# A change to a kernel

A Trainium2 kernel in raw Bass. Each change is traced through the code before it is run; then its result is given, and at the end why.

## The inputs

From the reference program:

~~~python
kernel_name = 'mk_perceiver_d1_seqx_r2_49ff15'
~~~

The reference program's inputs, by name, type and shape:

~~~text
x: float32 [1, 512, 512]
ctx_768: float32 [1, 8192, 384]
L0_xattn_Wq: float32 [512, 1024]
L0_xattn_Wk: float32 [384, 1024]
L0_xattn_Wv: float32 [384, 1024]
L0_xattn_Wo: float32 [1024, 512]
L0_xattn_bo: float32 [512]
L0_attn_Wq: float32 [512, 512]
L0_attn_Wk: float32 [512, 512]
L0_attn_Wv: float32 [512, 512]
L0_attn_Wo: float32 [512, 512]
L0_ffn_router_w: float32 [512, 8]
L0_ffn_w_in: float32 [8, 512, 512]
L0_ffn_b_in: float32 [8, 512]
L0_ffn_w_out: float32 [8, 512, 512]
L0_ffn_b_out: float32 [8, 512]
~~~

## The kernel

This version passes the check below. Parts that the changes do not touch are left out, as marked.

~~~python
import math
from contextlib import ExitStack
import concourse.bass as bass
import numpy as np
from concourse import mybir
F32 = mybir.dt.float32
F16 = mybir.dt.float16
ALU = mybir.AluOpType
ACT = mybir.ActivationFunctionType
X_AXIS = mybir.AxisListType.X
P = 128
D = 512
T = 512
QT = T // P
DT = D // P
EPS = 1e-5
NKEY = 8192
CTX = 384
CT = CTX // P
HX = 16
DH = 64
PAIRS = HX // 2
CHUNK = 2048
NCHUNK = NKEY // CHUNK
KB = CHUNK // P
DUOS = KB // 2
STEPS = 2 * DUOS
KT = CHUNK // 512
VW = 2 * DH + 1
CTX_SCALE = 16.0
W_SCALE = 256.0
KV_SCALE = 16.0
Q_SCALE = 16.0
P_SCALE = 256.0
M_UNIT = 64.0
KV_EVAC = KV_SCALE / (CTX_SCALE * W_SCALE)
EXP_SCALE = 1.0 / (Q_SCALE * KV_SCALE * math.sqrt(DH))
HS = 16
DS = D // HS
E = 8
# ... lines 41 to 70 stand in the diff
    for t in range(QT):
        i = nc.vector.bn_stats(stats[:, t, :], x[:, t, :])
    i.then_inc(ln_step, 1)
    dve.wait_ge(ln_step, 1)
    for t in range(QT):
        i = nc.vector.bn_aggr(mv[:, t, :], stats[:, t, :])
    i.then_inc(ln_step, 1)
    dve.wait_ge(ln_step, 2)
    nc.vector.tensor_scalar(rs[:, 0, :], mv[:, :, 1], EPS, None, ALU.add).then_inc(ln_step, 1)
    dve.wait_ge(root, 1)
    nc.vector.reciprocal(rs[:, 2, :], rs[:, 1, :]).then_inc(ln_step, 1)
    dve.wait_ge(ln_step, 4)
    nc.vector.tensor_tensor(rs[:, 3, :], rs[:, 2, :], rs[:, 2, :], ALU.mult).then_inc(ln_step, 1)
    dve.wait_ge(ln_step, 5)
    nc.vector.tensor_tensor(rs[:, 4, :], rs[:, 3, :], rs[:, 0, :], ALU.mult).then_inc(ln_step, 1)
    dve.wait_ge(ln_step, 6)
    nc.vector.tensor_scalar(rs[:, 5, :], rs[:, 4, :], -0.5, 1.5, ALU.mult, ALU.add).then_inc(ln_step, 1)
    dve.wait_ge(ln_step, 7)
    nc.vector.tensor_tensor(rs[:, 6, :], rs[:, 5, :], rs[:, 2, :], ALU.mult).then_inc(ln_step, 1)
    dve.wait_ge(ln_step, 8)
    for t in range(QT):
        i = nc.vector.tensor_scalar(xn[:, t, :], x[:, t, :], mv[:, t, 0:1], rs[:, 6, t:t + 1],
                                    ALU.subtract, ALU.mult)
# ... lines 94 to 96 left out
def prologue(nc, a, dram, keep):
    with ExitStack() as ctx:
        sb = lambda name, shape, dt=F32: ctx.enter_context(nc.sbuf_tensor(name, shape, dt))
        sem = lambda name: ctx.enter_context(nc.semaphore(name))
# ... lines 101 to 105 left out
        xnT = sb("xnT", [P, DT, T])
        wq = sb("wq", [P, DT, HX * DH])
        qout = sb("qout", [P, 2, T])
# ... lines 109 to 120 left out
        with nc.Block() as block:
            @block.sync
            def _(sp):
                sp.dma_start(x[:], a["x"][0].rearrange("(t p) d -> p t d", p=P)).then_inc(x_loaded, 16)
                sp.dma_start(wq[:], a["L0_xattn_Wq"].rearrange("(k p) n -> p k n", p=P)).then_inc(wq_loaded, 16)
                for n in range(NPIECE):
                    if n >= 2:
                        sp.wait_ge(ctx_lo, n - 1)
                    sp.dma_start(raw[:, n % 2], a["ctxT"].rearrange("(k p) n -> p k n", p=P)[
                        :, :, n * PIECE:(n + 1) * PIECE]).then_inc(raw_loaded[n % 2], 16)
            @block.gpsimd
            def _(pool):
# ... lines 133 to 135 left out
                for m in (keep.ident, keep.ident16):
                    nc.gpsimd.affine_select(out=m[:], in_=m[:], compare_op=ALU.not_equal, fill=1.0, base=0,
                                            pattern=[[-1, P]], channel_multiplier=1).then_inc(ident_set, 1)
            @block.scalar
            def _(act):
                act.wait_ge(ln_step, LN_VAR)
                nc.scalar.activation(rs[:, 1, :], rs[:, 0, :], ACT.Sqrt).then_inc(root, 1)
                for n in range(NPIECE):
                    act.wait_ge(raw_loaded[n % 2], 16 * (n // 2 + 1))
                    nc.scalar.activation(keep.ctx[:, 0, :, n * PIECE:(n + 1) * PIECE], raw[:, n % 2], ACT.Copy,
                                         scale=CTX_SCALE).then_inc(ctx_hi, 1)
                for n in range(PAIRS):
# ... lines 148 to 150 left out
                    nc.scalar.activation(qout[:, n % 2, :], ps[n % 4][:], ACT.Copy).then_inc(q_out, 1)
                    act.wait_ge(q_out, n + 1)
                    act.dma_start(dram.q[n], qout[:, n % 2, :]).then_inc(q_stored[n % 2], 16)
                for s in q_stored:
                    act.wait_ge(s, 16 * PAIRS // 2)
            @block.vector
            def _(dve):
# ... lines 158 to 162 left out
                for n in range(NPIECE):
                    dve.wait_ge(ctx_hi, n + 1)
                    nc.vector.scalar_tensor_tensor(
                        out=keep.ctx[:, 1, :, n * PIECE:(n + 1) * PIECE], in0=raw[:, n % 2], scalar=CTX_SCALE,
                        in1=keep.ctx[:, 0, :, n * PIECE:(n + 1) * PIECE], op0=ALU.mult,
                        op1=ALU.subtract).then_inc(ctx_lo, 1)
            @block.tensor
            def _(pe):
# ... lines 171 to 179 left out
                for n in range(PAIRS):
# ... lines 181 to 186 left out
def cross_attention(nc, a, dram, keep):
    with ExitStack() as ctx:
        sb = lambda name, shape, dt=F32: ctx.enter_context(nc.sbuf_tensor(name, shape, dt))
        sem = lambda name: ctx.enter_context(nc.semaphore(name))
        C = keep.ctx
        SA = sb("sa", [P, 2, 2, CHUNK], F16)
        SB = sb("sb", [P, 2, 2, CHUNK], F16)
        VT = sb("vt", [P, 2, KB, 2, VW], F16)
        QA = sb("qa", [P, 2, 2, T], F16)
        MB = sb("mb", [P, 2, 2, T], F16)
        w_raw = sb("w_raw", [P, 2, CT, P])
        w_hl = sb("w_hl", [P, 2, 2, CT, P], F16)
        q_raw = sb("q_raw", [P, T])
        p32 = sb("p32", [P, 2, 1024])
        ph = sb("ph", [P, RING, 1024], F16)
        pl = sb("pl", [P, RING, 1024], F16)
        acc = sb("acc", [P, 2, 2, 2, DH + 1])
        out = sb("out", [P, QT, 2, DH])
        rec = sb("rec", [P, 2, 2, 2])
        cmx = sb("cmx", [P, 2, QT, KT])
        cm = sb("cm", [P, 2, QT])
        m16 = sb("m16", [P, 2, 2, QT], F16)
        md = sb("md", [P, 2, QT])
        corr = sb("corr", [P, 2, 2, QT])
        ln_p = sb("ln_p", [P, 1])
        spair = [ctx.enter_context(nc.psum_tensor(f"scores{i}", [P, 2, 512], F32)) for i in range(2)]
        work = [ctx.enter_context(nc.psum_tensor(f"work{i}", [P, 512], F32)) for i in range(2)]
        O = ctx.enter_context(nc.psum_tensor("pv", [P, 2, 512], F32))
        O_view = O[:, :, 0:2 * VW].rearrange("p b (t n) -> p b t n", n=VW)
        scores_ready, exp_done, ph_ready = sem("scores_ready"), sem("exp_done"), sem("ph_ready")
        pl_ready, av_done, o_free = sem("pl_ready"), sem("av_done"), sem("o_free")
# ... lines 218 to 238 stand in the diff
                def load_w(p):
                    for n, w in enumerate(("wk_pairs", "wv_pairs")):
                        sp.dma_start(w_raw[:, n].rearrange("p k n -> p (k n)"),
                                     a[w][one_of(p)].rearrange("a p n -> (a p) n")).then_inc(w_loaded, 16)
                def load_q(p):
# ... lines 244 to 250 stand in the diff
                    sp.wait_ge(out_norm, p + 1)
                    sp.dma_start(dram.o[one_of(p)].rearrange("a p n -> (a p) n"),
                                 out[:].rearrange("p t h d -> p (t h d)")).then_inc(out_stored, 16)
                sp.sem_inc(out_stored, HEAD)
                load_w(0)
                load_q(0)
                with sp.Fori(0, PAIRS - 1) as p:
                    pair(p, False)
                pair(PAIRS - 1, True)
                sp.wait_ge(out_stored, 16 * PAIRS + HEAD)
            @block.gpsimd
            def _(pool):
                nc.gpsimd.memset(ln_p[:], math.log(P_SCALE)).then_inc(consts_set, 1)
                nc.gpsimd.memset(VT[:, :, :, :, DH:DH + 1], 1.0).then_inc(consts_set, 1)
                pool.wait_ge(consts_set, 2)
# ... lines 266 to 286 stand in the diff
                                                         w_hl[:, 1, w, k, :],
                                                         start=(k == 0 and (x, w) == (0, 0)),
# ... lines 289 to 296 stand in the diff
                        h = job[1]
                        pe.wait_ge(m_ready, 2 * item + h + 1)
                        for q in range(QT):
# ... lines 300 to 372 stand in the diff
                        for rows in (slice(0, DH), slice(DH, P)):
# ... lines 374 to 445 stand in the diff
                        rows = slice(h * DH, (h + 1) * DH)
# ... lines 447 to 455 stand in the diff
                        nc.vector.tensor_scalar(m16[:, par, h, :], cm[:, h, :], 1.0 / M_UNIT, None,
                                                ALU.mult).then_inc(m_ready, 1)
                        return
                    nc.vector.scalar_tensor_tensor(out=m16[:, par, h, :], in0=cm[:, h, :], scalar=1.0 / M_UNIT,
                                                   in1=m16[:, 1 - par, h, :], op0=ALU.mult,
                                                   op1=ALU.max).then_inc(m_ready, 1)
# ... lines 462 to 502 stand in the diff
                    if c == 0:
# ... lines 504 to 510 stand in the diff
                                scalar=corr[:, par, h, q:q + 1], in1=O_view[:, q // 2, q % 2, 0:DH + 1],
                                op0=ALU.mult, op1=ALU.add)
                    i.then_inc(o_part, 1)
                    dve.wait_ge(o_part, unit + 1)
                    for b in range(2):
# ... lines 516 to 561 stand in the diff
    angle = np.concatenate([angle, angle], axis=-1).T
    turn = np.zeros((P, P), np.float32)
    for n in range(P):
        d = n % DS
        if d < DS // 2:
            turn[n + DS // 2, n] = -1.0
        else:
            turn[n - DS // 2, n] = 1.0
    tile4 = lambda t: np.ascontiguousarray(np.tile(t, (P // DS, 1)).astype(np.float32))
    return tile4(np.cos(angle)), tile4(np.sin(angle)), turn
def self_attention(nc, a, dram, keep, x):
    with ExitStack() as ctx:
        sb = lambda name, shape, dt=F32: ctx.enter_context(nc.sbuf_tensor(name, shape, dt))
        sem = lambda name: ctx.enter_context(nc.semaphore(name))
        ident = keep.ident
        big = sb("big", [P, PAIRS, T])
        o_all = sb("o_all", [P, PAIRS, QT, P])
        wo_x = sb("wo_x", [P, PAIRS, D])
        bo = sb("bo", [P, D])
        xn = sb("xn_t", [P, QT, D])
        xT = sb("xT", [P, DT, T])
        w_at = {n: sb(f"w_{n}", [P, DT, D]) for n in ("Wq", "Wk", "Wv", "Wo")}
        cos, sin, turn, causal = sb("cos", [P, T]), sb("sin", [P, T]), sb("turn", [P, P]), sb("causal", [P, P])
        qk = sb("qk", [P, 2 * DT, T])
        v = sb("v", [P, QT, D])
        r0, r1, r2 = sb("r0", [P, T]), sb("r1", [P, T]), sb("r2", [P, T])
        pr = sb("pr", [P, 2, QT, T])
        pT = sb("pT", [P, 2, QT, T])
# ... lines 590 to 593 left out
        bank = [ctx.enter_context(nc.psum_tensor(f"bank{i}", [P, 512], F32)) for i in range(8)]
# ... lines 595 to 608 left out
        with nc.Block() as block:
            @block.sync
            def _(sp):
                for t in range(QT):
                    sp.dma_start(o_all[:, :, t, :], dram.o.rearrange("a p (t n) -> p a t n", t=QT)[:, :, t, :]
                                 ).then_inc(loaded["o"], 16)
                sp.dma_start(wo_x[:], a["L0_xattn_Wo"].rearrange("(k p) n -> p k n", p=P)).then_inc(loaded["wo_x"], 16)
                sp.dma_start(x[:], a["x"][0].rearrange("(t p) d -> p t d", p=P)).then_inc(loaded["x"], 16)
                sp.dma_start(bo[:], a["L0_xattn_bo"].rearrange("(o n) -> o n", o=1).broadcast_to([P, D])
                             ).then_inc(loaded["bo"], 16)
                for n in ("Wq", "Wk", "Wv", "Wo"):
                    sp.dma_start(w_at[n][:], a[f"attn_{n}T"].rearrange("(k p) n -> p k n", p=P)).then_inc(loaded[n], 16)
                for t, n in ((cos, "rope_cos"), (sin, "rope_sin"), (turn, "rope_turn"), (causal, "causal")):
                    sp.dma_start(t[:], a[n]).then_inc(loaded["rope"], 16)
            @block.tensor
            def _(pe):
                pe.wait_ge(loaded["o"], 16 * QT)
                for n in range(PAIRS):
                    if n >= 4:
                        pe.wait_ge(o_turned_out, n - 3)
                    for t in range(QT):
                        i = nc.tensor.transpose(bank[n % 4][:, t * P:(t + 1) * P], o_all[:, n, t, :], ident[:])
                    i.then_inc(o_turned, 1)
                pe.wait_ge(loaded["wo_x"], 16)
                pe.wait_ge(o_turned_out, PAIRS)
                for t in range(QT):
                    for k in range(PAIRS):
                        i = nc.tensor.matmul(bank[4 + t][:], oT[:, k, t * P:(t + 1) * P], wo_x[:, k, :],
                                             start=(k == 0), stop=(k == PAIRS - 1))
                    i.then_inc(y_ready, 1)
                pe.wait_ge(ln_step, LN_DONE)
                for d in range(DT):
                    for t in range(QT):
                        i = nc.tensor.transpose(bank[d][:, t * P:(t + 1) * P], xn[:, t, d * P:(d + 1) * P], ident[:])
                    i.then_inc(x_turned, 1)
                pe.wait_ge(x_turned_out, DT)
                for n in range(2 * DT):
# ... lines 646 to 651 left out
                    for k in range(DT):
                        i = nc.tensor.matmul(bank[4 + n % 4][:], w_at[name][:, k, m * P:(m + 1) * P], xT[:, k, :],
# ... lines 654 to 709 left out
            def _(act):
                act.wait_ge(ln_step, LN_VAR)
                nc.scalar.activation(rs[:, 1, :], rs[:, 0, :], ACT.Sqrt).then_inc(root, 1)
                for n in range(2 * DT):
                    act.wait_ge(proj, n + 1)
                    nc.scalar.activation(qk[:, n, :], bank[4 + n % 4][:], ACT.Copy).then_inc(proj_out, 1)
                for t in range(QT):
                    act.wait_ge(v_ready, t + 1)
                    nc.scalar.activation(v[:, t, :], bank[4 + t][:], ACT.Copy).then_inc(v_out, 1)
# ... lines 719 to 729 left out
                for n in range(HS):
# ... lines 731 to 737 left out
                    if n % 4 == 3:
                        act.wait_ge(av_ready, n // 4 + 1)
                        nc.scalar.activation(oT[:, n // 4, :], bank[6 + n // 4 % 2][:], ACT.Copy).then_inc(av_out, 1)
            @block.vector
            def _(dve):
                for n in range(PAIRS):
                    dve.wait_ge(o_turned, n + 1)
                    nc.vector.tensor_copy(oT[:, n, :], bank[n % 4][:]).then_inc(o_turned_out, 1)
# ... lines 746 to 751 left out
                for t in range(QT):
                    dve.wait_ge(y_ready, t + 1)
                    nc.vector.tensor_tensor(x[:, t, :], x[:, t, :], bank[4 + t][:], ALU.add).then_inc(x1_ready, 1)
                dve.wait_ge(x1_ready, 1 + QT)
                layer_norm_rows(nc, dve, x, xn, stats, mv, rs, ln_step, root)
                for d in range(DT):
                    dve.wait_ge(x_turned, d + 1)
                    nc.vector.tensor_copy(xT[:, d, :], bank[d][:]).then_inc(x_turned_out, 1)
                for n in range(2 * DT):
# ... lines 761 to 763 left out
                    nc.vector.tensor_tensor(r0[:], bank[n % 4][:], sin[:], ALU.mult).then_inc(rope_step, 1)
                    nc.vector.tensor_tensor(r1[:], qk[:, n, :], cos[:], ALU.mult).then_inc(rope_step, 1)
                    dve.wait_ge(rope_step, 2 * n + 2)
                    nc.vector.tensor_tensor(qk[:, n, :], r0[:], r1[:], ALU.add).then_inc(rope_done, 1)
                def soft(n):
# ... lines 769 to 780 left out
                    nc.vector.tensor_scalar(nb[:, n, :], mx[:, n, :], -1.0 / math.sqrt(DS), None,
                                            ALU.mult).then_inc(s_bias, 1)
# ... lines 783 to 795 left out
                for t in range(QT):
                    dve.wait_ge(z_ready, t + 1)
                    nc.vector.tensor_tensor(x[:, t, :], x[:, t, :], bank[t][:], ALU.add).then_inc(x2_ready, 1)
                dve.wait_ge(x2_ready, QT)
def experts(nc, a, keep, out, x):
    with ExitStack() as ctx:
        sb = lambda name, shape, dt=F32: ctx.enter_context(nc.sbuf_tensor(name, shape, dt))
        sem = lambda name: ctx.enter_context(nc.semaphore(name))
# ... lines 804 to 829 left out
        with nc.Block() as block:
            @block.sync
            def _(sp):
                def load(e, b, wait):
                    if wait:
                        sp.wait_ge(up_ready, HT * (e - 1))
                    sp.dma_start(w_in[:, b], a["L0_ffn_w_in"][one_of(e)].rearrange("e (k p) n -> p (e k) n", p=P)
                                 ).then_inc(in_loaded[b], 16)
                    if wait:
                        sp.wait_ge(down_ready, QT * (e - 1))
                    sp.dma_start(w_out[:, b], a["L0_ffn_w_out"][one_of(e)].rearrange("e (k p) n -> p (e k) n", p=P)
                                 ).then_inc(out_loaded[b], 16)
                for t, s in ((router, a["L0_ffn_router_w"].rearrange("(k p) n -> p k n", p=P)),
                             (b_in, a["b_in_columns"]), (b_out, a["L0_ffn_b_out"])):
                    sp.dma_start(t[:], s).then_inc(small_loaded, 16)
# ... lines 845 to 849 left out
                sp.wait_ge(down_out, QT * (E + 1))
                sp.dma_start(out[0].rearrange("(t p) d -> p t d", p=P), x[:]).then_inc(stored, 16)
                sp.wait_ge(stored, 16)
            @block.tensor
            def _(pe):
# ... lines 855 to 907 left out
            def _(act):
# ... lines 909 to 930 left out
            def _(dve):
# ... lines 932 to 941 left out
                nc.vector.tensor_scalar(lneg[:], lmax[:], -1.0, None, ALU.mult).then_inc(lg_step, 1)
# ... lines 943 to 959 left out
                nc.vector.tensor_tensor(gate[:], probs[:], left[:], ALU.subtract).then_inc(gates_ready, 1)
# ... lines 961 to 965 left out
                def add(e, column):
                    for t in range(QT):
                        dve.wait_ge(down_ready, QT * e + t + 1)
                        dve.wait_ge(down_out, QT * e + t + 1)
                        nc.vector.scalar_tensor_tensor(out=x[:, t, :], in0=down[t][:], scalar=gate[:, t, column],
                                                       in1=x[:, t, :], op0=ALU.mult, op1=ALU.add).then_inc(down_out, 1)
# ... lines 972 to 975 left out
def build(nc, a, out):
# ... lines 977 to 979 left out
    with ExitStack() as ctx:
        keep.ident = ctx.enter_context(nc.sbuf_tensor("ident", [P, P], F32))
        keep.ident16 = ctx.enter_context(nc.sbuf_tensor("ident16", [P, P], F16))
        with nc.sbuf_tensor("ctx_halves", [P, 2, CT, NKEY], F16) as keep.ctx:
# ... lines 984 to 1013 left out
~~~

## The check

Each version is built for the chip and then run in the instruction-level simulator with its race detector on. The run must end, and the outputs must be finite and agree with the reference within bounds. A version can fail by a data race, a semaphore race, a deadlock, NaN or inf, wrong values, a read of memory that it has not written, or a refusal by the build. The simulator fills memory that was never written with NaN and refuses most reads of bytes that still belong to an earlier tile.

## Change 1, to the kernel above

~~~diff
--- before.py
+++ after.py
@@ -41,30 +41,40 @@
 H = 512
 RING = 4
 HEAD = 4
+PSTEPS = NCHUNK * STEPS
+KV_KEYS = 256
+KV_JOBS = CHUNK // KV_KEYS
+LAG = 2
 def job_plan():
-    maxes = [[("M", h, q, k) for q in range(QT) for k in range(KT)] for h in range(2)]
-    a, b = maxes
-    steps = [[("K", k)] for k in range(KT)]
-    for v, n in zip(range(KT), (2, 2, 2, 1)):
-        steps.append([("V", v)] + [a.pop(0) for _ in range(n)])
-        if v < KT - 1:
-            steps.append([a.pop(0) for _ in range(3)])
-    steps[-1] += [b.pop(0)]
-    steps.append([b.pop(0) for _ in range(3)])
-    steps.append([("R", 0)] + [b.pop(0) for _ in range(2)])
-    steps += [[b.pop(0) for _ in range(3)] for _ in range(2)]
-    steps.append([b.pop(0) for _ in range(4)])
-    assert not a and not b and len(steps) == STEPS
+    steps = [[] for _ in range(STEPS)]
+    for t in range(KT):
+        for n in range(2):
+            steps[4 * t + n].append((("K", 2 * t + n), False))
+            steps[4 * t + 2 + n].append((("V", 2 * t + n), False))
+        at = [4 * t + 2, 4 * t + 2, 4 * t + 3, 4 * t + 3] if t < KT - 1 else [4 * t + 2] * 4
+        for q in range(QT):
+            steps[at[q]].append((("M", 0, q, t), False))
+        for q in range(QT):
+            s = 4 * t + 4 + q // 2
+            steps[s % STEPS].append((("M", 1, q, t), s >= STEPS))
+    steps[STEPS - 1].append((("R", 0), False))
+    steps[2].append((("R", 1), True))
+    for s in steps:
+        s.sort(key=lambda j: not j[1])
+        kv = [j for j in s if j[0][0] in "KV"]
+        rest = [j for j in s if j[0][0] not in "KV"]
+        s[:] = rest[:1] + kv + rest[1:]
     return steps
 PLAN = job_plan()
-JOBS = sum(map(len, PLAN)) + 1
-JOB_AT = {}
-for _step in PLAN:
-    for _job in _step:
-        JOB_AT[_job] = len(JOB_AT)
-JOB_AT[("R", 1)] = JOBS - 1
+JOBS = sum(map(len, PLAN))
+EARLY = [job for step in PLAN for job, late in step if not late]
+LATE = JOBS - len(EARLY)
+NUMBER = {job: n for n, (job, late) in enumerate(j for step in PLAN for j in step)}
+FIRST_NUMBER = {job: LATE + n for n, job in enumerate(EARLY)}
+KV_ORDER = {job: n for n, job in enumerate(j for j in EARLY if j[0] in "KV")}
 LAST_MAX = [("M", h, QT - 1, KT - 1) for h in range(2)]
-W_SPLIT_STEP = 12
+WK_STEP = STEPS - 2
+assert JOBS % 2 == 0
 def one_of(n):
     return slice(n, n + 1) if isinstance(n, int) else bass.ds(n, 1)
 def layer_norm_rows(nc, dve, x, xn, stats, mv, rs, ln_step, root):
@@ -218,21 +228,36 @@
         job_filled, job_free, out_stored = sem("job_filled"), sem("job_free"), sem("out_stored")
         hi_ready, corr_ready = sem("hi_ready"), sem("corr_ready")
         cm_ready, m_ready, md_ready = sem("cm_ready"), sem("m_ready"), sem("md_ready")
-        w_loaded, w_hi, w_split = sem("w_loaded"), sem("w_hi"), sem("w_split")
+        w_loaded, w_hi, w_split = sem("w_loaded"), [sem("wk_hi"), sem("wv_hi")], [sem("wk_split"), sem("wv_split")]
         q_loaded, q_hi, q_set = sem("q_loaded"), sem("q_hi"), sem("q_set")
         o_part, out_rec, out_norm = sem("o_part"), sem("out_rec"), sem("out_norm")
         consts_set = sem("consts_set")
         def after(n):
             return n + 1 + HEAD
-        def k_rows(h):
-            return (slice(0, DH), slice(DH, P)) if h == 0 else (slice(DH, P), slice(0, DH))
-        def chunk_steps(p, last):
-            for c in range(NCHUNK):
-                for d in range(STEPS):
-                    none = last and c == NCHUNK - 1
-                    yield c, d, p * NCHUNK + c, None if none else (c + 1) % NCHUNK
-        def corr_count(item_pair, c, h):
-            return (item_pair * (NCHUNK - 1) + c - 1) * 2 + h + 1
+        def early(item, job):
+            return item * JOBS + NUMBER[job]
+        def where(p, s, last):
+            c, d = divmod(s % PSTEPS, STEPS)
+            pair = p + s // PSTEPS
+            return pair, c, d, pair * NCHUNK + c, None if last and c == NCHUNK - 1 else (c + 1) % NCHUNK
+        def corr_count(pair, c, h):
+            return (pair * (NCHUNK - 1) + c - 1) * 2 + h + 1
+        def jobs_of(p, s, last):
+            pair, c, d, item, nxt = where(p, s, last)
+            for job, late in PLAN[d]:
+                if late:
+                    yield (item + 1) * JOBS + NUMBER[job], job, pair, item, c
+                elif nxt is not None:
+                    yield (item + 1) * JOBS + NUMBER[job], job, (pair + 1 if nxt == 0 else pair), item + 1, nxt
+        def run_pairs(eng, step, finish):
+            for s in range(LAG):
+                step(0, s, False)
+            with eng.Fori(0, PAIRS - 1) as p:
+                for s in range(LAG, PSTEPS + LAG):
+                    step(p, s, False)
+            for s in range(LAG, PSTEPS):
+                step(PAIRS - 1, s, True)
+            finish()
         with nc.Block() as block:
             @block.sync
             def _(sp):
@@ -244,7 +269,8 @@
                     sp.dma_start(q_raw[:], dram.q[one_of(p)].rearrange("a p n -> (a p) n")).then_inc(q_loaded, 16)
                 def pair(p, last):
                     if not last:
-                        sp.wait_ge(w_split, p + 1)
+                        for s in w_split:
+                            sp.wait_ge(s, p + 1)
                         load_w(p + 1)
                         sp.wait_ge(q_set, 2 * p + 2)
                         load_q(p + 1)
@@ -266,21 +292,19 @@
                 nc.gpsimd.memset(SB[DH:DH + 1], M_UNIT).then_inc(consts_set, 1)
             @block.tensor
             def _(pe):
-                def job(item, c, job):
-                    n = JOB_AT[job]
-                    W = work[n % 2]
-                    par = c % 2
-                    pe.wait_ge(job_free, after(item * JOBS + n - 2))
+                def fill(n, bank, job, item, c, k_done):
+                    W, par = work[bank], c % 2
+                    pe.wait_ge(job_free, after(n - 2))
                     if job[0] == "K":
-                        keys = slice(c * CHUNK + job[1] * 512, c * CHUNK + (job[1] + 1) * 512)
+                        keys = slice(c * CHUNK + job[1] * KV_KEYS, c * CHUNK + (job[1] + 1) * KV_KEYS)
                         for k in range(CT):
                             for w, x in [(0, 0), (0, 1), (1, 0)]:
-                                i = nc.tensor.matmul(W[:], w_hl[:, 0, w, k, :], C[:, x, k, keys],
+                                i = nc.tensor.matmul(W[:, 0:KV_KEYS], w_hl[:, 0, w, k, :], C[:, x, k, keys],
                                                      start=(k == 0 and (w, x) == (0, 0)),
                                                      stop=(k == CT - 1 and (w, x) == (1, 0)))
                     elif job[0] == "V":
-                        for b in range(4):
-                            k0 = c * CHUNK + (job[1] * 4 + b) * P
+                        for b in range(KV_KEYS // P):
+                            k0 = c * CHUNK + job[1] * KV_KEYS + b * P
                             for k in range(CT):
                                 for x, w in [(0, 0), (0, 1), (1, 0)]:
                                     i = nc.tensor.matmul(W[:, b * P:(b + 1) * P], C[:, x, k, k0:k0 + P],
@@ -289,8 +313,8 @@
                                                          stop=(k == CT - 1 and (x, w) == (1, 0)))
                     elif job[0] == "M":
                         _, h, q, kt = job
-                        if (q, kt) == (0, 0):
-                            pe.wait_ge(job_free, after(item * JOBS + JOB_AT[("K", KT - 1)]))
+                        if h == 0 and q == 0:
+                            pe.wait_ge(job_free, after(k_done(("K", 2 * kt + 1))))
                         i = nc.tensor.matmul(W[:], QA[:, par, h, q * P:(q + 1) * P],
                                              SA[:, par, h, kt * 512:(kt + 1) * 512], start=True, stop=True)
                     else:
@@ -300,73 +324,86 @@
                             i = nc.tensor.matmul(W[0:1, q * P:(q + 1) * P], m16[:, par, h, q:q + 1],
                                                  keep.ident16[:], start=True, stop=True)
                     i.then_inc(job_filled, 1)
-                def scores(item, c, d):
+                def scores(item, c, d, b):
                     g = item * STEPS + d
                     h, par = d // DUOS, c % 2
-                    if d % DUOS == 0:
-                        pe.wait_ge(job_free, after(item * JOBS + JOB_AT[("R", h)]))
-                    pe.wait_ge(exp_done, after(g - 2))
-                    for b in range(2):
-                        kb = (d % DUOS) * 2 + b
-                        nc.tensor.matmul(spair[d % 2][:, b, :], SA[:, par, h, kb * P:(kb + 1) * P],
-                                         QA[:, par, h, :], start=True, stop=False)
-                        i = nc.tensor.matmul(spair[d % 2][:, b, :], SB[0:DH + 1, par, h, kb * P:(kb + 1) * P],
-                                             MB[0:DH + 1, par, h, :], start=False, stop=True)
-                    i.then_inc(scores_ready, 1)
-                def weigh(item, c, d):
+                    if b == 0:
+                        if d == 0:
+                            pe.wait_ge(job_free, after(early(item, ("R", 0))))
+                        if d == DUOS:
+                            pe.wait_ge(job_free, after(early(item + 1, ("R", 1))))
+                        pe.wait_ge(exp_done, after(g - 2))
+                    kb = (d % DUOS) * 2 + b
+                    nc.tensor.matmul(spair[d % 2][:, b, :], SA[:, par, h, kb * P:(kb + 1) * P],
+                                     QA[:, par, h, :], start=True, stop=False)
+                    i = nc.tensor.matmul(spair[d % 2][:, b, :], SB[0:DH + 1, par, h, kb * P:(kb + 1) * P],
+                                         MB[0:DH + 1, par, h, :], start=False, stop=True)
+                    if b == 1:
+                        i.then_inc(scores_ready, 1)
+                def weigh(item, c, d, b):
                     g = item * STEPS + d
                     h, par, at = d // DUOS, c % 2, d % RING
-                    if d % DUOS == 0:
-                        pe.wait_ge(o_free, after(2 * item + h - 1))
-                    pe.wait_ge(pl_ready, after(g))
-                    for b in range(2):
-                        kb = (d % DUOS) * 2 + b
-                        for q in range(QT):
-                            o = (q % 2) * VW
-                            cols = slice(b * T + q * P, b * T + (q + 1) * P)
-                            nc.tensor.matmul(O[:, q // 2, o:o + VW], ph[:, at, cols], VT[:, par, kb, h, :],
-                                             start=(kb == 0 and q % 2 == 0), stop=False, skip_group_check=True)
-                            i = nc.tensor.matmul(O[:, q // 2, o:o + DH + 1], pl[:, at, cols],
-                                                 VT[:, par, kb, h, 0:DH + 1], start=False,
-                                                 stop=(kb == KB - 1), skip_group_check=True)
-                    i.then_inc(av_done, 1)
-                def pair(p, last):
-                    for c, d, item, nxt in chunk_steps(p, last):
-                        if d == 0:
-                            job(item, c, ("R", 1))
-                        scores(item, c, d)
-                        if nxt is not None:
-                            if nxt == 0 and d == 0:
-                                pe.wait_ge(w_split, p + 2)
-                            if nxt < 2 and d == KT:
-                                pe.wait_ge(q_set, 2 * p + (3 if nxt == 0 else 2))
-                            for j in PLAN[d]:
-                                job(item + 1, nxt, j)
-                        s = c * STEPS + d - 2
-                        if s >= 0:
-                            weigh(p * NCHUNK + s // STEPS, s // STEPS, s % STEPS)
-                    for d in (STEPS - 2, STEPS - 1):
-                        weigh(p * NCHUNK + NCHUNK - 1, NCHUNK - 1, d)
-                for s in (scores_ready, av_done, job_filled):
-                    pe.sem_inc(s, HEAD)
+                    if b == 0:
+                        if d % DUOS == 0:
+                            pe.wait_ge(o_free, after(2 * item + h - 1))
+                        pe.wait_ge(pl_ready, after(g))
+                    kb = (d % DUOS) * 2 + b
+                    for q in range(QT):
+                        o = (q % 2) * VW
+                        cols = slice(b * T + q * P, b * T + (q + 1) * P)
+                        nc.tensor.matmul(O[:, q // 2, o:o + VW], ph[:, at, cols], VT[:, par, kb, h, :],
+                                         start=(kb == 0 and q % 2 == 0), stop=False, skip_group_check=True)
+                        i = nc.tensor.matmul(O[:, q // 2, o:o + DH + 1], pl[:, at, cols],
+                                             VT[:, par, kb, h, 0:DH + 1], start=False,
+                                             stop=(kb == KB - 1), skip_group_check=True)
+                    if b == 1:
+                        i.then_inc(av_done, 1)
+                def step(p, s, last):
+                    pair, c, d, item, nxt = where(p, s, last)
+                    jobs = [(n, NUMBER[job] % 2, job, it, ch, lambda k: (item + 1) * JOBS + NUMBER[k])
+                            for n, job, _, it, ch in jobs_of(p, s, last)]
+                    if nxt == 0:
+                        if d < 3 and d % 2 == 0:
+                            pe.wait_ge(w_split[d // 2], pair + 2)
+                    if nxt is not None and nxt < 2 and d == 2:
+                        pe.wait_ge(q_set, 2 * pair + (3 if nxt == 0 else 2))
+                    scores(item, c, d, 0)
+                    for j in jobs[0:1]:
+                        fill(*j)
+                    scores(item, c, d, 1)
+                    for j in jobs[1:2]:
+                        fill(*j)
+                    lagging = None
+                    if s >= LAG:
+                        _, c2, d2, item2, _ = where(p, s - LAG, last)
+                        weigh(item2, c2, d2, 0)
+                    for j in jobs[2:3]:
+                        fill(*j)
+                    if s >= LAG:
+                        weigh(item2, c2, d2, 1)
+                    for j in jobs[3:]:
+                        fill(*j)
+                def finish():
+                    for d in range(STEPS - LAG, STEPS):
+                        for b in range(2):
+                            weigh(PAIRS * NCHUNK - 1, NCHUNK - 1, d, b)
+                for s, n in ((scores_ready, 0), (av_done, 0), (job_filled, LATE)):
+                    pe.sem_inc(s, HEAD + n)
                 pe.wait_ge(consts_set, 3)
-                pe.wait_ge(w_split, 1)
+                for s in w_split:
+                    pe.wait_ge(s, 1)
                 pe.wait_ge(q_set, 1)
-                for step in PLAN:
-                    for j in step:
-                        job(0, 0, j)
-                with pe.Fori(0, PAIRS - 1) as p:
-                    pair(p, False)
-                pair(PAIRS - 1, True)
+                for job in EARLY:
+                    n = FIRST_NUMBER[job]
+                    fill(n, n % 2, job, 0, 0, FIRST_NUMBER.__getitem__)
+                run_pairs(pe, step, finish)
             @block.scalar
             def _(act):
-                def w_high(p, first=False):
+                def w_high(n, p, job_number=None):
                     act.wait_ge(w_loaded, 32 * p + 32)
-                    if not first:
-                        act.wait_ge(job_filled, after((p * NCHUNK - 1) * JOBS + JOB_AT[("V", KT - 1)]))
-                    for n in range(2):
-                        i = nc.scalar.activation(w_hl[:, n, 0], w_raw[:, n], ACT.Copy, scale=W_SCALE)
-                    i.then_inc(w_hi, 1)
+                    if job_number is not None:
+                        act.wait_ge(job_filled, after(job_number))
+                    nc.scalar.activation(w_hl[:, n, 0], w_raw[:, n], ACT.Copy, scale=W_SCALE).then_inc(w_hi[n], 1)
                 def q_high(p, par):
                     act.wait_ge(q_loaded, 16 * p + 16)
                     for h in range(2):
@@ -374,72 +411,63 @@
                             i = nc.scalar.activation(QA[rows, par, h, :], q_raw[h * DH:(h + 1) * DH, :], ACT.Copy,
                                                      scale=Q_SCALE)
                     i.then_inc(q_hi, 1)
-                def job(p, item, c, job):
-                    n = JOB_AT[job]
-                    W = work[n % 2]
-                    par = c % 2
+                def drain(n, bank, job, pair, item, c):
+                    W, par = work[bank], c % 2
                     if job[0] == "K":
-                        keys = slice(job[1] * 512, (job[1] + 1) * 512)
-                        act.wait_ge(job_filled, after(item * JOBS + n))
-                        nc.scalar.activation(SA[0:DH, par, 0, keys], W[0:DH, :], ACT.Copy, scale=KV_EVAC)
-                        nc.scalar.activation(SB[0:DH, par, 0, keys], W[0:DH, :], ACT.Copy,
+                        keys = slice(job[1] * KV_KEYS, (job[1] + 1) * KV_KEYS)
+                        act.wait_ge(job_filled, after(n))
+                        nc.scalar.activation(SA[0:DH, par, 0, keys], W[0:DH, 0:KV_KEYS], ACT.Copy, scale=KV_EVAC)
+                        nc.scalar.activation(SB[0:DH, par, 0, keys], W[0:DH, 0:KV_KEYS], ACT.Copy,
                                              scale=KV_EVAC).then_inc(hi_ready, 1)
-                        nc.scalar.activation(SB[0:DH, par, 1, keys], W[DH:P, :], ACT.Copy, scale=KV_EVAC)
-                        nc.scalar.activation(SA[DH:P, par, 1, keys], W[DH:P, :], ACT.Copy,
+                        nc.scalar.activation(SB[0:DH, par, 1, keys], W[DH:P, 0:KV_KEYS], ACT.Copy, scale=KV_EVAC)
+                        nc.scalar.activation(SA[DH:P, par, 1, keys], W[DH:P, 0:KV_KEYS], ACT.Copy,
                                              scale=KV_EVAC).then_inc(hi_ready, 1)
                     elif job[0] == "V":
-                        act.wait_ge(job_filled, after(item * JOBS + n))
-                        v = VT[:, par, job[1] * 4:(job[1] + 1) * 4].rearrange("p k h n -> p (k h) n")
-                        nc.scalar.activation(v[:, :, 0:DH], W[:].rearrange("p (k n) -> p k n", n=DH), ACT.Copy,
-                                             scale=KV_EVAC).then_inc(hi_ready, 1)
+                        act.wait_ge(job_filled, after(n))
+                        v = VT[:, par, job[1] * 2:(job[1] + 1) * 2].rearrange("p k h n -> p (k h) n")
+                        nc.scalar.activation(v[:, :, 0:DH], W[:, 0:KV_KEYS].rearrange("p (k n) -> p k n", n=DH),
+                                             ACT.Copy, scale=KV_EVAC).then_inc(hi_ready, 2)
                     elif job[0] == "R" and c > 0:
                         h = job[1]
-                        act.wait_ge(md_ready, corr_count(p, c, h))
+                        act.wait_ge(md_ready, corr_count(pair, c, h))
                         nc.scalar.activation(corr[:, par, h, :], md[:, h, :], ACT.Exp,
                                              scale=M_UNIT * EXP_SCALE).then_inc(corr_ready, 1)
-                def step(g, d):
+                def step(p, s, last):
+                    pair, c, d, item, nxt = where(p, s, last)
+                    g = item * STEPS + d
                     act.wait_ge(scores_ready, after(g))
                     act.wait_ge(pl_ready, after(g - 2))
                     nc.scalar.activation(p32[:, d % 2, :], spair[d % 2][:].rearrange("p b n -> p (b n)"), ACT.Exp,
                                          bias=ln_p[:], scale=EXP_SCALE).then_inc(exp_done, 1)
-                def high(g, d):
+                    if nxt is not None and nxt < 2 and d == 0:
+                        act.wait_ge(scores_ready, after(item * STEPS - 1))
+                        q_high(pair + 1 if nxt == 0 else pair, nxt)
+                    if nxt == 0 and d == 0:
+                        w_high(1, pair + 1, early(item, ("V", KV_JOBS - 1)))
+                    for n, job, pr, it, ch in jobs_of(p, s, last):
+                        drain(n, NUMBER[job] % 2, job, pr, it, ch)
+                    if nxt == NCHUNK - 1 and d == WK_STEP and not last:
+                        w_high(0, pair + 1, early(item + 1, ("K", KV_JOBS - 1)))
                     act.wait_ge(av_done, after(g - RING))
                     act.wait_ge(exp_done, after(g))
                     nc.scalar.activation(ph[:, d % RING, :], p32[:, d % 2, :], ACT.Copy).then_inc(ph_ready, 1)
-                def pair(p, last):
-                    for c, d, item, nxt in chunk_steps(p, last):
-                        g = item * STEPS + d
-                        step(g, d)
-                        if d == 0:
-                            job(p, item, c, ("R", 1))
-                        if nxt is not None:
-                            if nxt < 2 and d == 0:
-                                act.wait_ge(scores_ready, after(item * STEPS - 1))
-                                q_high(p + 1 if nxt == 0 else p, nxt)
-                            for j in PLAN[d]:
-                                job(p + 1 if nxt == 0 else p, item + 1, nxt, j)
-                            if nxt == NCHUNK - 1 and d == W_SPLIT_STEP and not last:
-                                w_high(p + 1)
-                        high(g, d)
                 for s in (exp_done, ph_ready):
                     act.sem_inc(s, HEAD)
                 act.wait_ge(consts_set, 3)
-                w_high(0, first=True)
+                w_high(0, 0)
+                w_high(1, 0)
                 q_high(0, 0)
-                for s in PLAN:
-                    for j in s:
-                        job(0, 0, 0, j)
-                with act.Fori(0, PAIRS - 1) as p:
-                    pair(p, False)
-                pair(PAIRS - 1, True)
+                for job in EARLY:
+                    n = FIRST_NUMBER[job]
+                    drain(n, n % 2, job, 0, 0, 0)
+                run_pairs(act, step, lambda: None)
             @block.vector
             def _(dve):
-                def w_low(p):
-                    dve.wait_ge(w_hi, p + 1)
-                    for n in range(2):
-                        i = nc.vector.scalar_tensor_tensor(out=w_hl[:, n, 1], in0=w_raw[:, n], scalar=W_SCALE,
-                                                           in1=w_hl[:, n, 0], op0=ALU.mult, op1=ALU.subtract)
-                    i.then_inc(w_split, 1)
+                def w_low(n, p):
+                    dve.wait_ge(w_hi[n], p + 1)
+                    nc.vector.scalar_tensor_tensor(out=w_hl[:, n, 1], in0=w_raw[:, n], scalar=W_SCALE,
+                                                   in1=w_hl[:, n, 0], op0=ALU.mult,
+                                                   op1=ALU.subtract).then_inc(w_split[n], 1)
                 def q_low(n, par):
                     dve.wait_ge(q_hi, n)
                     for h in range(2):
@@ -447,9 +475,9 @@
                         i = nc.vector.scalar_tensor_tensor(out=MB[0:DH, par, h, :], in0=q_raw[rows, :], scalar=Q_SCALE,
                                                            in1=QA[rows, par, h, :], op0=ALU.mult, op1=ALU.subtract)
                     i.then_inc(q_set, 1)
-                def new_maximum(p, item, c, h):
+                def new_maximum(n, pair, item, c, h):
                     par = c % 2
-                    dve.wait_ge(job_free, after(item * JOBS + JOB_AT[LAST_MAX[h]]))
+                    dve.wait_ge(job_free, after(n))
                     nc.vector.tensor_reduce(cm[:, h, :], cmx[:, h], X_AXIS, ALU.max).then_inc(cm_ready, 1)
                     dve.wait_ge(cm_ready, 2 * item + h + 1)
                     if c == 0:
@@ -462,41 +490,42 @@
                     dve.wait_ge(m_ready, 2 * item + h + 1)
                     nc.vector.tensor_tensor(md[:, h, :], m16[:, 1 - par, h, :], m16[:, par, h, :],
                                             ALU.subtract).then_inc(md_ready, 1)
-                def job(p, item, c, job):
-                    n = JOB_AT[job]
-                    W = work[n % 2]
-                    par = c % 2
+                def drain(n, bank, job, pair, item, c):
+                    W, par = work[bank], c % 2
+                    if job[0] in "KV":
+                        hi_count = (item * len(KV_ORDER) + KV_ORDER[job]) * 2
                     if job[0] == "K":
-                        keys = slice(job[1] * 512, (job[1] + 1) * 512)
+                        keys = slice(job[1] * KV_KEYS, (job[1] + 1) * KV_KEYS)
                         for h in range(2):
-                            hi, lo = k_rows(h)
-                            dve.wait_ge(hi_ready, item * 3 * KT + 2 * job[1] + h + 1)
+                            hi, lo = (slice(0, DH), slice(DH, P)) if h == 0 else (slice(DH, P), slice(0, DH))
+                            dve.wait_ge(hi_ready, hi_count + h + 1)
                             i = nc.vector.scalar_tensor_tensor(
-                                out=SA[lo, par, h, keys], in0=W[hi, :], scalar=KV_EVAC, in1=SA[hi, par, h, keys],
-                                op0=ALU.mult, op1=ALU.subtract)
+                                out=SA[lo, par, h, keys], in0=W[hi, 0:KV_KEYS], scalar=KV_EVAC,
+                                in1=SA[hi, par, h, keys], op0=ALU.mult, op1=ALU.subtract)
                         i.then_inc(job_free, 1)
                     elif job[0] == "V":
-                        dve.wait_ge(hi_ready, item * 3 * KT + 2 * KT + job[1] + 1)
-                        v = VT[:, par, job[1] * 4:(job[1] + 1) * 4].rearrange("p k h n -> p (k h) n")
+                        dve.wait_ge(hi_ready, hi_count + 2)
+                        v = VT[:, par, job[1] * 2:(job[1] + 1) * 2].rearrange("p k h n -> p (k h) n")
                         nc.vector.scalar_tensor_tensor(
-                            out=v[:, :, DH + 1:VW], in0=W[:].rearrange("p (k n) -> p k n", n=DH), scalar=KV_EVAC,
-                            in1=v[:, :, 0:DH], op0=ALU.mult, op1=ALU.subtract).then_inc(job_free, 1)
+                            out=v[:, :, DH + 1:VW], in0=W[:, 0:KV_KEYS].rearrange("p (k n) -> p k n", n=DH),
+                            scalar=KV_EVAC, in1=v[:, :, 0:DH], op0=ALU.mult, op1=ALU.subtract).then_inc(job_free, 1)
                     elif job[0] == "M":
                         _, h, q, kt = job
-                        dve.wait_ge(job_filled, after(item * JOBS + n))
+                        dve.wait_ge(job_filled, after(n))
                         nc.vector.tensor_reduce(cmx[:, h, q, kt:kt + 1], W[:], X_AXIS, ALU.max).then_inc(job_free, 1)
                         if job == LAST_MAX[h]:
-                            new_maximum(p, item, c, h)
+                            new_maximum(n, pair, item, c, h)
                     else:
                         h = job[1]
-                        dve.wait_ge(job_filled, after(item * JOBS + n))
+                        dve.wait_ge(job_filled, after(n))
                         nc.vector.tensor_scalar(MB[DH:DH + 1, par, h, :], W[0:1, :], -1.0, None,
                                                 ALU.mult).then_inc(job_free, 1)
-                def low(g, d):
+                def low(item, d):
+                    g = item * STEPS + d
                     dve.wait_ge(ph_ready, after(g))
                     nc.vector.tensor_tensor(pl[:, d % RING, :], p32[:, d % 2, :], ph[:, d % RING, :],
                                             ALU.subtract).then_inc(pl_ready, 1)
-                def gather(p, item, c, h):
+                def gather(pair, item, c, h):
                     unit = 2 * item + h
                     par = c % 2
                     dve.wait_ge(av_done, after(unit * DUOS + DUOS - 1))
@@ -504,7 +533,7 @@
                         for b in range(2):
                             i = nc.vector.tensor_copy(acc[:, h, b], O_view[:, b, :, 0:DH + 1])
                     else:
-                        dve.wait_ge(corr_ready, corr_count(p, c, h))
+                        dve.wait_ge(corr_ready, corr_count(pair, c, h))
                         for q in range(QT):
                             i = nc.vector.scalar_tensor_tensor(
                                 out=acc[:, h, q // 2, q % 2, :], in0=acc[:, h, q // 2, q % 2, :],
@@ -516,46 +545,51 @@
                         i = nc.vector.tensor_tensor(acc[:, h, b, :, 0:DH], acc[:, h, b, :, 0:DH],
                                                     O_view[:, b, :, DH + 1:VW], ALU.add)
                     i.then_inc(o_free, 1)
-                def finish_pair(p, item):
+                def finish_pair(pair, item):
                     dve.wait_ge(o_free, after(2 * item + 1))
                     nc.vector.reciprocal(rec[:], acc[:, :, :, :, DH]).then_inc(out_rec, 1)
-                    dve.wait_ge(out_rec, p + 1)
-                    dve.wait_ge(out_stored, 16 * p + HEAD)
+                    dve.wait_ge(out_rec, pair + 1)
+                    dve.wait_ge(out_stored, 16 * pair + HEAD)
                     for h in range(2):
                         for q in range(QT):
                             i = nc.vector.tensor_scalar(
                                 out[:, q, h, :], acc[:, h, q // 2, q % 2, 0:DH], rec[:, h, q // 2, q % 2:q % 2 + 1],
                                 1.0 / KV_SCALE, ALU.mult, ALU.mult)
                     i.then_inc(out_norm, 1)
-                def pair(p, last):
-                    for c, d, item, nxt in chunk_steps(p, last):
-                        if d == 0:
-                            job(p, item, c, ("R", 1))
-                        if nxt is not None:
-                            if nxt < 2 and d == 0:
-                                q_low(2 * p + (3 if nxt == 0 else 2), nxt)
-                            for j in PLAN[d]:
-                                job(p + 1 if nxt == 0 else p, item + 1, nxt, j)
-                            if nxt == NCHUNK - 1 and d == W_SPLIT_STEP and not last:
-                                w_low(p + 1)
-                        low(item * STEPS + d, d)
-                        if d == DUOS + 1:
-                            gather(p, item, c, 0)
-                        if d == 1 and c > 0:
-                            gather(p, item - 1, c - 1, 1)
-                    item = p * NCHUNK + NCHUNK - 1
-                    gather(p, item, NCHUNK - 1, 1)
-                    finish_pair(p, item)
-                for s in (pl_ready, o_free, job_free):
-                    dve.sem_inc(s, HEAD)
-                w_low(0)
+                def step(p, s, last):
+                    pair, c, d, item, nxt = where(p, s, last)
+                    if s >= 1:
+                        _, _, d1, item1, _ = where(p, s - 1, last)
+                        low(item1, d1)
+                    if nxt is not None and nxt < 2 and d == 0:
+                        q_low(2 * pair + (3 if nxt == 0 else 2), nxt)
+                    if nxt == 0 and d == 0:
+                        w_low(1, pair + 1)
+                    for n, job, pr, it, ch in jobs_of(p, s, last):
+                        drain(n, NUMBER[job] % 2, job, pr, it, ch)
+                    if nxt == NCHUNK - 1 and d == WK_STEP and not last:
+                        w_low(0, pair + 1)
+                    if d == DUOS + LAG - 1:
+                        gather(pair, item, c, 0)
+                    if d == LAG - 1 and s >= STEPS:
+                        pair0, c0, _, item0, _ = where(p, s - STEPS, last)
+                        gather(pair0, item0, c0, 1)
+                        if c0 == NCHUNK - 1:
+                            finish_pair(pair0, item0)
+                def finish():
+                    item = PAIRS * NCHUNK - 1
+                    low(item, STEPS - 1)
+                    gather(PAIRS - 1, item, NCHUNK - 1, 1)
+                    finish_pair(PAIRS - 1, item)
+                for s, n in ((pl_ready, 0), (o_free, 0), (job_free, LATE)):
+                    dve.sem_inc(s, HEAD + n)
+                w_low(0, 0)
+                w_low(1, 0)
                 q_low(1, 0)
-                for s in PLAN:
-                    for j in s:
-                        job(0, 0, 0, j)
-                with dve.Fori(0, PAIRS - 1) as p:
-                    pair(p, False)
-                pair(PAIRS - 1, True)
+                for job in EARLY:
+                    n = FIRST_NUMBER[job]
+                    drain(n, n % 2, job, 0, 0, 0)
+                run_pairs(dve, step, finish)
 def rope_constants():
     inv = (np.float32(1.0) / np.float32(10000.0) ** (np.arange(0, DS, 2, dtype=np.float32) / np.float32(DS)))
     angle = np.outer(np.arange(T, dtype=np.float32), inv.astype(np.float32)).astype(np.float32)
~~~

### Trace

1. The hunks, in order.
- Plan: K and V jobs of 256 keys, each entry tagged late or not; new JOBS, EARLY, LATE, NUMBER, FIRST_NUMBER, KV_ORDER, WK_STEP.
- Semaphores: `w_hi` and `w_split` become lists; `where`, `jobs_of` and `run_pairs` replace `chunk_steps`.
- sync: waits on both `w_split`.
- PE: `fill` replaces `job`, on `work[0/1]`; `scores` and `weigh` are split by b; `job_filled` is seeded with HEAD + LATE.
- ACT: `w_high` per weight, `drain` writing SA, SB, VT and corr; V adds 2 to `hi_ready`.
- DVE: `w_low` per weight, `drain`, `low` one step behind, `gather` and `finish_pair` moved; `job_free` is seeded with HEAD + LATE.

2. The plan by hand, with KT=4 and STEPS=16. There are 8 K, 8 V, 16 M of head 0, 16 M of head 1 and 2 R, so JOBS = 50, which is even. The late ones are M1 of tile 3 (s = 16, 16, 17, 17, so steps 0, 0, 1, 1) and R1 in step 2: LATE = 5, EARLY = 45. After the sort, step 0 is M1q0t3, K0, M1q1t3 (NUMBER 0, 1, 2). Step 1 is M1q2t3, K1, M1q3t3 (3, 4, 5). Step 2 is R1, V0, M0q0t0, M0q1t0 (6 to 9). Step 14 holds 43 to 47, with V6 = 44, and step 15 is R0 = 48, V7 = 49.

3. Do the first trips count correctly? FIRST_NUMBER runs 5 to 49. Both job semaphores start at 9. Job 5 needs `job_free` ≥ after(3) = 8, job 6 needs 9, and job 7 needs 10, which job 5's drain supplies. Filling job 5 gives `job_filled` = 10 = after(5). After the prelude both reach 54, and frame 1 starts with n = 50, whose wait is after(50) = 55. The seeds are right.

4. Does a middle frame count correctly? In item i every step yields late and early jobs with `(item + 1) * JOBS + NUMBER[job]`. All 50 numbers occur in order, and each K, V, M and R drain increments `job_free` once. Banks alternate, since consecutive NUMBERs alternate and 50 is even. The count holds across `Fori`, because s = 64 and 65 give pair p + 1, and the next trip starts at s = 2.

5. `hi_ready`: K adds 1 twice and V adds 2, so 32 per item; `hi_count = (item * 16 + KV_ORDER[job]) * 2`. K waits for +1 and +2, V for +2. This agrees.

6. Could K0 of item+1 overwrite SA still in use? It targets parity 1 − par, last read by scores(item−1, 15). PE issues K0's fill after those, and ACT writes only after `job_filled` of K0. The Trainium skill's tensor engine page says matmuls complete in program order, so this closes. For VT, V0 is filled in step 2 as `jobs[1]`, while the last reader weigh(item−1, 15) ran in step 1; the same order closes it. M0 of tile t waits for K(2t+1) through `k_done`; M1 comes later.

7. Weights: at nxt == 0, d == 0, ACT overwrites Wv after `early(item, ("V", 7))`, the final V read with the old pair. Wk is overwritten in step 14 at nxt == 3, after K7 (41) of that frame. PE waits `w_split[0]` ≥ pair + 2 at d = 0 and `w_split[1]` at d = 2, before K0 and V0. Sync reloads `w_raw` only after both splits. `q_high` waits for the scores of the previous item, the last readers of that QA parity.

8. Maxima: the order is head 0 in step 14 and head 1 in step 1 of the next frame, so `m_ready` = 2·item + h + 1 and `corr_count` increase in sequence. `cmx[:, 1]` is next written in step 4, after the step 1 reduction, whose `cm_ready` is waited for. `low` precedes the drains in each DVE step, so PE's `pl_ready` for s−2 was supplied one step back. `gather` at d = 1 fires at s = 17, 33, 49 and 65, with `finish_pair` at 65.

9. Now the last trip: pair 7, c = 3, item 31, `last` True, so `nxt` is None. `jobs_of` drops the early jobs but still yields the late ones with n = 32·50 + NUMBER: 1600, 1602, 1603, 1605, 1606. Do the semaphores keep up with these gaps? All jobs to 1599 are done, so both semaphores stand at 1604.

10. Step 0 of item 31.
- M1q0t3: n = 1600. PE waits `job_free` ≥ after(1598) = 1603, met, and `job_filled` becomes 1605. DVE waits for after(1600) = 1605, met, and `job_free` becomes 1605.
- M1q1t3: n = 1602. PE waits `job_free` ≥ after(1600) = 1605, met, and `job_filled` becomes 1606. DVE's line `dve.wait_ge(job_filled, after(n))` asks for 1607.

K0 (1601) was never filled, so the count is one short.

11. Can another increment arrive? PE next comes to M1q2t3 in step 1, n = 1603, with `pe.wait_ge(job_free, after(n - 2))` = 1606. `job_free` stands at 1605, and DVE is the only source of more. Before it, scores for step 1 wait only for `exp_done` of the previous item's step 15, and the lagging weigh of step 0 needs `pl_ready` for the previous item's step 14; neither frees DVE. PE and DVE then hold each other. Nothing in the printed lines adds to these semaphores for a skipped job.

12. A cross-check: even with no stall there, the last item makes only 5 late increments, a top of 1609, while `scores` at d = DUOS waits for after(early(32, ("R", 1))) = after(1606) = 1611. That wait cannot be met either.

13. Remaining places. PSUM use stays 4 + 2 + 2 banks. The 256-column fills lie within one bank, and the drains read the same 256. ACT and DVE still take turns on a work bank through `hi_ready`. `finish` runs only after the final item and is never reached on DVE.

14. Weighing: steps 3 to 8 close for the prelude and all items up to 30, with no race visible in the printed lines. The numbering gap of steps 9 to 11 is certain on every schedule. The forecast is that the run stops in the last chunk of the last pair, with DVE waiting on `job_filled` and PE on `job_free`.

Verdict before the run: it deadlocks (chance of passing: 3 in 100).

### Result

The version deadlocked.

~~~text
DeadlockException: Deadlock detected!
simulate(): machine quiescent with 47 timeline(s) still parked — deadlock:
  core 0 I-10311: parked on SemWait { wait: SyncWait { sync_type: semaphore, id: 121, ant_name: Some("job_filled"), wait_mode: sem_ge_imm, wait_value: Some(1607), wait_reg: None }, receive_overhead_ns: 7 }
  core 0 I-10409: parked on SemWait { wait: SyncWait { sync_type: semaphore, id: 96, ant_name: Some("barrier_Pool_Activation_PE_DVE_SP_gather"), wait_mode: sem_ge_imm, wait_value: Some(4), wait_reg: None }, receive_overhead_ns: 8 }
  core 0 I-355: parked on SemWait { wait: SyncWait { sync_type: semaphore, id: 139, ant_name: Some("out_norm"), wait_mode: sem_ge_imm, wait_value: Some(8), wait_reg: None }, receive_overhead_ns: 0 }
  core 0 I-5995: parked on SemWait { wait: SyncWait { sync_type: semaphore, id: 122, ant_name: Some("job_free"), wait_mode: sem_ge_imm, wait_value: Some(1606), wait_reg: None }, receive_overhead_ns: 29 }
[cut]
~~~

## Trying a fix

Steps 9 to 12 found it: `job_filled` 1607 is DVE's wait for job 1602, `job_free` 1606 is PE's for 1603; the message is cut after that. Last-frame late jobs need consecutive numbers, matching banks, and the same number in the `DUOS` wait.

~~~diff
--- before.py
+++ after.py
@@ -70,4 +70,5 @@
 EARLY = [job for step in PLAN for job, late in step if not late]
 LATE = JOBS - len(EARLY)
+LAST_NUMBER = {job: n for n, job in enumerate(j for step in PLAN for j, late in step if late)}
 NUMBER = {job: n for n, (job, late) in enumerate(j for step in PLAN for j in step)}
 FIRST_NUMBER = {job: LATE + n for n, job in enumerate(EARLY)}
@@ -243,9 +244,11 @@
         def corr_count(pair, c, h):
             return (pair * (NCHUNK - 1) + c - 1) * 2 + h + 1
+        def numbers(nxt):
+            return LAST_NUMBER if nxt is None else NUMBER
         def jobs_of(p, s, last):
             pair, c, d, item, nxt = where(p, s, last)
             for job, late in PLAN[d]:
                 if late:
-                    yield (item + 1) * JOBS + NUMBER[job], job, pair, item, c
+                    yield (item + 1) * JOBS + numbers(nxt)[job], job, pair, item, c
                 elif nxt is not None:
                     yield (item + 1) * JOBS + NUMBER[job], job, (pair + 1 if nxt == 0 else pair), item + 1, nxt
@@ -325,5 +328,5 @@
                                                  keep.ident16[:], start=True, stop=True)
                     i.then_inc(job_filled, 1)
-                def scores(item, c, d, b):
+                def scores(item, c, d, b, nxt):
                     g = item * STEPS + d
                     h, par = d // DUOS, c % 2
@@ -332,5 +335,5 @@
                             pe.wait_ge(job_free, after(early(item, ("R", 0))))
                         if d == DUOS:
-                            pe.wait_ge(job_free, after(early(item + 1, ("R", 1))))
+                            pe.wait_ge(job_free, after((item + 1) * JOBS + numbers(nxt)[("R", 1)]))
                         pe.wait_ge(exp_done, after(g - 2))
                     kb = (d % DUOS) * 2 + b
@@ -361,5 +364,5 @@
                 def step(p, s, last):
                     pair, c, d, item, nxt = where(p, s, last)
-                    jobs = [(n, NUMBER[job] % 2, job, it, ch, lambda k: (item + 1) * JOBS + NUMBER[k])
+                    jobs = [(n, numbers(nxt)[job] % 2, job, it, ch, lambda k: (item + 1) * JOBS + NUMBER[k])
                             for n, job, _, it, ch in jobs_of(p, s, last)]
                     if nxt == 0:
@@ -368,8 +371,8 @@
                     if nxt is not None and nxt < 2 and d == 2:
                         pe.wait_ge(q_set, 2 * pair + (3 if nxt == 0 else 2))
-                    scores(item, c, d, 0)
+                    scores(item, c, d, 0, nxt)
                     for j in jobs[0:1]:
                         fill(*j)
-                    scores(item, c, d, 1)
+                    scores(item, c, d, 1, nxt)
                     for j in jobs[1:2]:
                         fill(*j)
@@ -446,5 +449,5 @@
                         w_high(1, pair + 1, early(item, ("V", KV_JOBS - 1)))
                     for n, job, pr, it, ch in jobs_of(p, s, last):
-                        drain(n, NUMBER[job] % 2, job, pr, it, ch)
+                        drain(n, numbers(nxt)[job] % 2, job, pr, it, ch)
                     if nxt == NCHUNK - 1 and d == WK_STEP and not last:
                         w_high(0, pair + 1, early(item + 1, ("K", KV_JOBS - 1)))
@@ -567,5 +570,5 @@
                         w_low(1, pair + 1)
                     for n, job, pr, it, ch in jobs_of(p, s, last):
-                        drain(n, NUMBER[job] % 2, job, pr, it, ch)
+                        drain(n, numbers(nxt)[job] % 2, job, pr, it, ch)
                     if nxt == NCHUNK - 1 and d == WK_STEP and not last:
                         w_low(0, pair + 1)
~~~

The five late jobs of item 31 become 1600 to 1604 on banks 0, 1, 0, 1, 0, so each wait for `n - 2` again names the previous job on its bank. Both counts end at 1609, which is what the `DUOS` wait now asks. Earlier frames keep their numbers. The risk is a second fault in the never-reached tail: the last `gather`, `finish_pair`, or the comparison of values. By the printed counts that tail closes, so a pass is likely. Chance of passing: 89 in 100.

The patched version passed the check.

The run confirms that items 0 to 31 and the tail finish with values in bounds and no race reported; the patched version was not run on a chip. The patch cures the fault: the waits in the last frame now ask only for counts that jobs which really run supply. It gives up nothing of the change. The new `DUOS` wait was needed as well, but no run tested that hunk, or the bank hunks, alone.

## Why change 1 failed

The rule comes from the code: a wait for a count that no instruction can produce never ends. `n` serves both as a job's name and as the count of increments before it, and that holds only while no number is skipped without a seed to make up for it. The parked `out_norm` wait for 8 follows from the `finish_pair` that DVE never reaches.

Before the change no number was skipped before the last job: each item ran its own `("R", 1)`, numbered `JOBS - 1` directly after the plan.

A chip would hang too (not run); the Trainium skill's page "Debugging Trainium Hangs" lists unsatisfiable semaphore waits as a usual cause.

The trace in hindsight. Steps 9 to 11 decided it, with the start value 1604 and the gap at 1601. Recounted: 9 + 1595 jobs = 1604, and the late numbers 0, 2, 3, 5, 6 and the lagging waits of step 11 agree.

Step 12's second unmet wait, 1611 against a top of 1609, was a real fault that the failing run never reached. In the patched version `numbers(nxt)[("R", 1)]` is 4 there, so the wait asks for 1609. The failing run supports the counts up to item 30, because it got as far as the wait for 1607. The later gathers and `finish` were first reached by the run of the patched version, which passed. No deciding step rested on left-out lines.

To carry over. When a semaphore wait is computed from a job's number and a last iteration skips some jobs, count the increments that really occur there and compare them with every wait that uses the full numbering.
